# A change to a kernel

A Trainium2 kernel in raw Bass for eight cores. Each change is traced through the code before it is run; then its result is given, and at the end why.

## The inputs

The reference program's inputs, by name, type and shape, before any split over the cores:

~~~text
x: float32 [4, 1024, 512]
ctx_1024: float32 [4, 1024, 512]
L0_attn_Wq: float32 [512, 512]
L0_attn_Wk: float32 [512, 512]
L0_attn_Wv: float32 [512, 512]
L0_attn_Wo: float32 [512, 512]
L0_attn_bo: float32 [512]
L0_xattn_wq: float32 [512, 512]
L0_xattn_wk: float32 [512, 512]
L0_xattn_wv: float32 [512, 512]
L0_xattn_wo: float32 [512, 512]
L0_ffn_kernel: float32 [512, 512]
L0_ffn_bias: float32 [512]
L0_ffn_a: float32 [512, 16]
L0_ffn_b: float32 [16, 512]
~~~

## The kernel

This version passes the check below. Parts that the changes do not touch are left out, as marked.

~~~python
from contextlib import ExitStack
import numpy as np
import concourse.bass as bass
from concourse import mybir
F32 = mybir.dt.float32
F32R = mybir.dt.float32r
BF16 = mybir.dt.bfloat16
ALU = mybir.AluOpType
ACT = mybir.ActivationFunctionType
RED = bass.bass_isa.ReduceOp
AX = mybir.AxisListType.X
P = 128
D = 512
C = D // P
HEADS = 16
HD = D // HEADS
EPS = 1e-5
MASKED = -1.0e30
def mm3(pe, out, lhsT, rhs, first, last):
    (lh, ll), (rh, rl) = lhsT, rhs
    pe.matmul(out, lh, rh, start=first, stop=False)
    pe.matmul(out, lh, rl, start=False, stop=False)
    return pe.matmul(out, ll, rh, start=False, stop=last)
def transposes(pe, bank, src, ident):
    for i, s in enumerate(src):
        last = pe.transpose(bank[:, i * P:(i + 1) * P], s, ident)
    return last
def decoder(nc, x, cxT, Wq, Wk, WvT, Wo, bo, wqT, wkT, wvT, woT, w, bias, aT, b, ident_in, masks_in, out):
    N = x.shape[0]
    OWN = cxT.shape[1]
    T, TQ = N // P, OWN // P
    HALF = OWN // 2
    H = 4
    SCALE_LIN = float(1.0 / np.sqrt(np.float32(HD))) / D
    RANK = aT.shape[0]
    ROUND = 1.5 * 2.0 ** 23
    PAIRS = OWN // P
    R = P // 2
    U = R // 8
    NU = 2 * U
    K = 3 * HD
    FIRST = U + 2
    LAG = 2
    PT = U
    SCALE = float(np.float32(1.0) / np.sqrt(np.float32(HD)))
    qk = nc.dram_tensor("qk", (2, 2, D, OWN), F32, kind="Internal").ap()
    vd = nc.dram_tensor("vd", (OWN, D), F32, kind="Internal").ap()
    nmd = nc.dram_tensor("nmd", (2, 2, HEADS, U, 8), F32, kind="Internal").ap()
# ... lines 49 to 51 left out
    def sb(name, shape, dt=F32, at=ctx):
        used[at] = used.get(at, 0) + int(np.prod(shape[1:])) * (2 if dt is BF16 else 4)
        return at.enter_context(nc.sbuf_tensor(name, shape, dt))
    def pair(name, shape, at=ctx):
        return sb(name + "_hi", shape, F32R, at), sb(name + "_lo", shape, F32R, at)
    def sem(name):
        return nc.alloc_semaphore(name)
    def sems(name, n):
        return [sem(f"{name}{i}") for i in range(n)]
    with ctx:
        ps = ctx.enter_context(nc.psum_tensor("psum", [P, 8, 512], F32))
        xt = sb("xt", [P, TQ, D])
        h = sb("h", [P, H, D])
        eq = sb("eq", [P, 2, D])
        ident, identr, identb = sb("ident", [P, P]), sb("identr", [P, P], F32R), sb("identb", [P, P], BF16)
        bob = sb("bob", [P, D])
        maskf = [sb(f"maskf{i}", [P, HEADS, 8]) for i in range(2)]
        mask = [sb(f"mask{i}", [P, HEADS, 8], BF16) for i in range(2)]
        aTs, bs = sb("aT", [RANK, D]), sb("b", [RANK, D])
        bn, mv, rstd = sb("bn", [P, H, 6]), sb("mv", [P, H, 2]), sb("rstd", [P, H])
        power, spare, ones = sb("power", [P, 1]), sb("spare", [P, 1]), sb("ones", [P, HD])
        nmq, smq, rsq = (sb(n, [P, TQ]) for n in ("nmq", "smq", "rsq"))
        nmk, smk, rsk = (sb(n, [P, C]) for n in ("nmk", "smk", "rsk"))
        top, topall, step, inv = (sb(n, [P, 1]) for n in ("top", "topall", "step", "inv"))
        mx = sb("mx", [P, NU])
        nm = [sb(f"nm{i}", [P, P], F32R) for i in range(2)]
        nmt = [sb(f"nmt{i}", [2 * U, P], F32R) for i in range(2)]
        def over(*users):
            got, size = [], 0
            for user in users[:-1]:
                with ExitStack() as at:
                    got.append(user(at))
                    size = max(size, used[at])
            before = used[ctx]
            got.append(users[-1](ctx))
            if (rest := size - (used[ctx] - before)) > 0:
                sb(f"rest{before}", [P, rest // 4])
            return got
        xo, cT_hi, hT3 = over(
            lambda at: sb("xo", [P, T - TQ, D], F32, at),
            lambda at: sb("cT_hi", [P, C, OWN], F32R, at),
# ... lines 93 to 118 left out
        hT2 = M
        wq, (vt, oT, avs, o) = over(
            lambda at: pair("wq", [P, C, D], at),
            lambda at: ([sb(f"vt{i}", [P, NU, HD], F32, at) for i in range(PAIRS)], pair("oT", [P, C, P], at),
                        sb("avs", [P, C * R], F32, at), sb("o", [P, C, R], F32, at)))
# ... lines 124 to 127 left out
        qs, ks = [qs0, qs1, qs2, qs3], [ks0, ks1] + ks23
        wvl, wff = wq, wk
        wvT_s, wo_s = [a[:, :, :] for a in wk], [a[:, :, :] for a in qT]
        raw0, qg = over(lambda at: sb("raw0", [P, C, D], F32, at), lambda at: sb("qg", [P, NU, P], F32R, at))
        raw1, kg = over(lambda at: sb("raw1", [P, C, D], F32, at), lambda at: sb("kg", [P, NU, P], F32R, at))
        rows = [xt[:, t, :] for t in range(TQ)] + [xo[:, t, :] for t in range(T - TQ)]
        raw_q, raw_k = ek[:, :, 0:D], ek[:, :, D:2 * D]
        av = ps[:, 6, 0:256].rearrange("p (c r) -> p c r", c=C)
        av_s = avs[:, :].rearrange("p (c r) -> p c r", c=C)
        misc = ps[:, 7, :]
        den = misc[:, 0:C * R].rearrange("p (c r) -> p c r", c=C)
        den_last = ps[:, 0, 0:C * R].rearrange("p (c r) -> p c r", c=C)
        ld_id, ld_c, ld_vo, ld_x, ld_w = sem("ld_id"), sem("ld_c"), sems("ld_vo", C), sems("ld_x", T), sems("ld_w", 2)
        ld_ct, ld_xk, ld_xv, ld_xq, ld_xo, ld_f = (sem(n) for n in ("ld_ct", "ld_xk", "ld_xv", "ld_xq", "ld_xo", "ld_f"))
        ld_bb = sem("ld_bb")
        setup, setup_pool = sem("setup"), sem("setup_pool")
        vo_hi, v_lo, o_lo_w = sem("vo_hi"), sem("v_lo"), sem("o_lo_w")
        vo_pe, vow_hi, vow_lo = sem("vo_pe"), sem("vow_hi"), sem("vow_lo")
        w_hi, wq_lo, wq_lo_rest, wk_lo, wk_lo_rest = (
            sem(n) for n in ("w_hi", "wq_lo", "wq_lo_rest", "wk_lo", "wk_lo_rest"))
        ct_hi, ct_lo, ct_lo_rest, xv_lo_rest = sem("ct_hi"), sem("ct_lo"), sem("ct_lo_rest"), sem("xv_lo_rest")
        xk_hi, xk_lo, xv_hi, xv_lo, xq_hi, xq_lo, xo_hi, xo_lo = (
            sem(n) for n in ("xk_hi", "xk_lo", "xv_hi", "xv_lo", "xq_hi", "xq_lo", "xo_hi", "xo_lo"))
        bn_ready, var_eps, var_ready, rstd_ready, h_ready = (sem(n) for n in ("bn", "ve", "var", "rstd", "h_ready"))
        hn_hi, hn_lo, xb_done = sem("hn_hi"), sem("hn_lo"), sem("xb")
        hT_pe, hT_hi, hT_lo = sem("hT_pe"), sem("hT_hi"), sem("hT_lo")
        q_pe, q_max, q_exp = sem("q_pe"), sem("q_max"), sem("q_exp")
        qT_pe, qT_hi, qT_lo = sem("qT_pe"), sem("qT_hi"), sem("qT_lo")
        k_pe, k_max, k_exp = sem("k_pe"), sem("k_max"), sem("k_exp")
        kn_pe, kn_hi, kn_lo = sem("kn_pe"), sem("kn_hi"), sem("kn_lo")
        M_pe, M_hi, M_lo = sem("M_pe"), sem("M_hi"), sem("M_lo")
        rq_ready, rk_ready, c_scale = sem("rq"), sem("rk"), sem("c_scale")
        c_pe, c_hi, c_done = sem("c_pe"), sem("c_hi"), sem("c_done")
        o_pe, x1_done = sem("o_pe"), sem("x1_done")
        kp_pe, kp_hi, kp_lo, st_k = sem("kp_pe"), sem("kp_hi"), sem("kp_lo"), sems("st_k", 2)
        vp_pe, vp_out, st_v = sem("vp_pe"), sem("vp_out"), sems("st_v", TQ)
        qp_pe, qp_hi, qp_lo, st_q = sem("qp_pe"), sem("qp_hi"), sem("qp_lo"), sems("st_q", PAIRS)
        top_ready, all_ready, q_step, lora, ffn_whole, ffn_hi, ffn_lo = (
            sem(n) for n in ("top_r", "all_r", "q_step", "lora", "ffn_whole", "ffn_hi", "ffn_lo"))
        ld_ks, ld_qs, ld_v = sems("ld_ks", PAIRS), sems("ld_qs", PAIRS), sems("ld_v", PAIRS)
        g_pe, g_max = sem("g_pe"), sem("g_max")
        nm_hi, nm_lo, nm_pe, nm_t, nm_st = (sem(n) for n in ("nm_hi", "nm_lo", "nm_pe", "nm_t", "nm_st"))
        nm_ld = sems("nm_ld", 2)
        qg_done, kg_done = sem("qg_done"), sem("kg_done")
        t_pe, t_exp, a_pe = sem("t_pe"), sem("t_exp"), sem("a_pe")
# ... lines 173 to 179 left out
        def probs(k):
            w = R - 8 * (k % U)
            wide = R if w > R // 2 else R // 2
            return pt[k % PT][:, 0:HEADS * wide].rearrange("p (c r) -> p c r", c=HEADS)[:, :, 0:w]
        def parts(w):
            return [slice(0, 8), slice(8, 16)] if w > R // 2 else [slice(0, 16)]
        def banks(n, w):
            flat = ps[:, n:n + (2 if w > R // 2 else 1), :].rearrange("p a n -> p (a n)")
            return flat.rearrange("p (c r) -> p c r", c=HEADS)[:, :, 0:w]
        def scores(k):
            return banks(3 * (k % 2), 8 * (k % U + 1))
        def shifted(k):
            w = R - 8 * (k % U)
            return banks(3 * (k % 2) + (1 if w > R // 2 else 2), w)
        def turn_bank(n):
            return n % 2 if n < T else 2 + n % 2 if n < T + 2 else 4 + n % T if n < T + TQ else 4 if n == T + TQ + PAIRS - 2 else 7
        def qT_bank(t):
            return 5 + 2 * (t % 2)
        VO_ORDER = (1, 3, 0, 2)
        def k_banks(dc):
            n = (4, 6, 2, 4)[dc]
            return ps[:, n:n + 2, :]
        def halves(t):
            return (slice(0, D // 2), slice(D // 2, D)) if t == TQ - 1 else (slice(0, D),)
        def feed_bank(t, i):
            return ps[:, (3, 7, 1, 2)[t] + 3 * i, :]
        def y_bank(p):
            return ps[:, 7 if p < PAIRS - 1 else 3, :]
        def turned(n):
            if n < T:
                return [a[:, :, n * P:(n + 1) * P] for a in hT_v]
            if n < T + TQ:
                return [a[:, :, (n - T) * P:(n - T + 1) * P] for a in hT2]
            return [a[:, :, :] for a in hT3[n % 2]]
        sides = [("key", 0), ("low", 0), ("low", 1), ("low", 2), ("low", 3), ("key", 1), ("key", 2), ("key", 3)]
        def side(kind, i):
            return sides.index((kind, i)) % 2
        def val_bank(t):
            return (6, 7, 2, 5)[t]
        def q_bank(half, two):
            return ps[:, ((4, 5), (7, 6))[half][two], :].rearrange("p (c n) -> p c n", c=2)
        def first_chunks(eng, g, hl, q):
            quad = slice(HD * q, HD * (q + 1))
            eng.dma_start(qs[0][HD * g:HD * (g + 1), :, :].rearrange("d (c q) r -> d c q r", q=4)[:, :, q, :].bitcast(F32),
                          qres[hl][quad, :, 0:P].bitcast(F32)).then_inc(ld_qs[0], 16)
        @block.sync
        def _(sp):
            def load_vo(c):
                sp.dma_start(raw0[:, c, :], WvT[c * P:(c + 1) * P, :]).then_inc(ld_vo[c], 16)
                sp.dma_start(raw1[:, c, :], Wo[c * P:(c + 1) * P, :]).then_inc(ld_vo[c], 16)
            def load_x(t):
                sp.dma_start(rows[t], x[t * P:(t + 1) * P, :]).then_inc(ld_x[t], 16)
            def load_whole(dst, src, done):
                sp.dma_start(dst, src.rearrange("(c p) n -> p c n", p=P)).then_inc(done, 16)
# ... lines 234 to 240 left out
            load_x(2)
            load_whole(raw_q, Wq, ld_w[0])
            for t in range(3, T):
                load_x(t)
            load_whole(raw_k, Wk, ld_w[1])
            sp.dma_start(bob[:, :], bo.partition_broadcast(P)).then_inc(ld_c, 16)
            for i in range(2):
# ... lines 248 to 262 left out
            def store_k(g):
                sp.wait_ge(kp_lo, g + 1)
                for hl in range(2):
                    sp.dma_start(qk[1, hl, g * P:(g + 1) * P, :], kres[g % 2][hl][:, :].bitcast(F32)).then_inc(st_k[g % 2], 16)
            def store_q(p):
                sp.wait_ge(qp_lo, 2 * (p // 2 + 1))
                own = slice(p % 2 * P, (p % 2 + 1) * P)
                for hl in range(2):
                    sp.dma_start(qk[0, hl].rearrange("(c p) r -> p c r", p=P)[:, :, p * P:(p + 1) * P],
                                 qres[hl][:, :, own].bitcast(F32)).then_inc(st_q[p], 16)
            def store_v(t):
                sp.wait_ge(vp_out, t + 1)
                sp.dma_start(vd[t * P:(t + 1) * P, :], vals[:, t % 2, :]).then_inc(st_v[t], 16)
            def load_chunks(i, p):
                dst, done = ((qs, ld_qs), (ks, ld_ks))[i]
                for g in range(3):
                    hl = (0, 0, 1)[g] if i == 0 else (0, 1, 0)[g]
                    sp.dma_start(dst[p][HD * g:HD * (g + 1), :, :].bitcast(F32),
                                 qk[i, hl].rearrange("(c d) r -> d c r", d=HD)[:, :, p * P:(p + 1) * P]
                                 ).then_inc(done[p], 16)
            store_v(0)
            store_v(1)
            sp.wait_ge(xb_done, TQ)
            sp.dma_start(bob[:, :], bias.partition_broadcast(P)).then_inc(ld_bb, 16)
            store_k(0)
            sp.wait_ge(xq_lo, 1)
# ... lines 289 to 308 left out
            def maxima(p, hd):
                sp.wait_ge(nm_t, 2 * p + (hd + 1))
                if p > 0:
                    sp.wait_ge(nm_ld[hd], 16 * p)
                for hl in range(2):
                    sp.dma_start(nmd[hd, hl].rearrange("c u r -> u c r"), nmt[hd][U * hl:U * (hl + 1), :].bitcast(F32)
                                 .rearrange("u (c r) -> u c r", c=HEADS)).then_inc(nm_st, 16)
                sp.wait_ge(nm_st, 64 * p + 32 * (hd + 1))
                sp.dma_start(qs[p][K:K + 2, :, R * hd:R * (hd + 1)].bitcast(F32),
                             nmd[hd].rearrange("l c u r -> l c (u r)")).then_inc(nm_ld[hd], 16)
            def store_y(t):
                for i, cols in enumerate(halves(t)):
                    sp.wait_ge(f_done, t + 1 + i)
                    sp.dma_start(out[t * P:(t + 1) * P, cols], rows[t][:, cols]).then_inc(st_y[t], 16)
            def load_v(p):
                sp.dma_start(vt[p][:, :, :], vf[p * P * HEADS:(p + 1) * P * HEADS, :].rearrange(
                    "(t p) e -> p t e", p=P)).then_inc(ld_v[p], 16)
# ... lines 326 to 339 left out
            maxima(1, 1)
            load_chunks(1, 3)
            load_v(2)
            maxima(2, 0)
            load_v(3)
            for p in range(2, PAIRS):
                maxima(p, 1)
                if p + 1 < PAIRS:
                    maxima(p + 1, 0)
            for t in range(TQ):
                store_y(t)
            for t in range(TQ):
                sp.wait_ge(st_y[t], 16 * len(halves(t)))
        @block.gpsimd
        def _(pool):
            pool.memset(power[:, :], -0.5).then_inc(setup_pool, 1)
            pool.memset(ones[:, :], 1.0).then_inc(setup_pool, 1)
            pool.wait_ge(setup_pool, 2)
            def root(n):
                pool.wait_ge(var_ready, n + 1)
                pool.tensor_tensor(rstd[:, n % H:n % H + 1], mv[:, n % H, 1:2], power[:, :], ALU.pow
                                   ).then_inc(rstd_ready, 1)
            def low_wo(c):
                pool.wait_ge(vo_hi, 2 * c + 2)
                pool.tensor_tensor(wo_s[1][:, c, :], raw1[:, c, :], wo_s[0][:, c, :], ALU.subtract).then_inc(o_lo_w, 1)
            def low_wq(c):
                pool.wait_ge(w_hi, 1)
                pool.tensor_tensor(wq[1][:, c, :], raw_q[:, c, :], wq[0][:, c, :], ALU.subtract).then_inc(wq_lo, 1)
            def low_wk(c):
                pool.wait_ge(w_hi, 2)
                pool.tensor_tensor(wk[1][:, c, :], raw_k[:, c, :], wk[0][:, c, :], ALU.subtract).then_inc(wk_lo, 1)
            def low_rows(t):
                pool.wait_ge(hn_hi, t + 1)
                pool.tensor_tensor(hn[1][:, t, :], h[:, t % H, :], hn[0][:, t, :], ALU.subtract).then_inc(hn_lo, 1)
            def low_whole(dst, src, hi, done):
                pool.wait_ge(hi, 1)
                pool.tensor_tensor(dst[1], src, dst[0], ALU.subtract).then_inc(done, 1)
            low_wo(0)
            root(0)
            low_wo(1)
            root(1)
            low_wo(2)
            low_wo(3)
            root(2)
            low_rows(0)
            low_rows(1)
            root(3)
            low_wq(0)
            low_wq(1)
            root(4)
            low_rows(2)
            root(5)
            for t in range(3, T):
                low_rows(t)
                if t + 3 < T:
                    root(t + 3)
                if t - 3 < 3:
                    low_wk(t - 3)
            low_whole([a[:, 0:2, :] for a in cT], raw0[:, 0:2, :], ct_hi, ct_lo)
            low_whole([a[:, 0:2, :] for a in wvl], raw0[:, 0:2, :], xv_hi, xv_lo)
            pool.wait_ge(ld_c, 80)
            pool.wait_ge(h_ready, TQ)
            for t in range(TQ):
                pool.tensor_tensor(rows[t], rows[t], bob[:, :], ALU.add).then_inc(xb_done, 1)
            low_whole([a[:, :, :] for a in wk], raw1[:, :, :], xk_hi, xk_lo)
            pool.wait_ge(top_ready, 1)
            pool.partition_all_reduce(topall[:, :], top[:, :], P, RED.max).then_inc(all_ready, 1)
            low_whole(xq, raw1[:, :, :], xq_hi, xq_lo)
            root(T)
            root(T + 1)
# ... lines 410 to 431 left out
            def last_bias(t):
                pool.wait_ge(h_ready, T + TQ + t + 1)
                pool.tensor_tensor(rows[t], rows[t], bob[:, :], ALU.add).then_inc(xb2_done, 1)
            pool.wait_ge(ld_bb, 16)
            for p in range(PAIRS):
                for k in range(NU):
                    if p < PAIRS - 1:
                        unit(p, k)
                    if p > 0 and k == U + 2:
                        root(T + TQ + p - 1)
                    if p > 0 and k == U + 4:
                        last_bias(p - 1)
            root(T + TQ + TQ - 1)
            last_bias(TQ - 1)
        @block.vector
        def _(v):
            def stats(n, src):
                v.bn_stats(bn[:, n % H, :], src).then_inc(bn_ready, 1)
                v.wait_ge(bn_ready, n + 1)
                v.memset(spare[:, :], 0.0)
                v.bn_aggr(mv[:, n % H, :], bn[:, n % H, :]).then_inc(var_eps, 1)
                v.wait_ge(var_eps, n + 1)
                v.tensor_scalar(mv[:, n % H, 1:2], mv[:, n % H, 1:2], EPS, None, ALU.add).then_inc(var_ready, 1)
            def layernorm(n, src):
                if H <= n < T + H:
                    v.wait_ge(hn_lo, n - H + 1)
                v.wait_ge(rstd_ready, n + 1)
                v.tensor_scalar(h[:, n % H, :], src, mv[:, n % H, 0:1], rstd[:, n % H:n % H + 1],
                                ALU.subtract, ALU.mult).then_inc(h_ready, 1)
            def first_stats(t):
                v.wait_ge(ld_x[t], 16)
                stats(t, rows[t])
            def first_norm(t):
                layernorm(t, rows[t])
            def turn_low(n):
                v.wait_ge(hT_hi, n + 1)
                bank = ps[:, turn_bank(n), :].rearrange("p (c n) -> p c n", c=C)
                v.tensor_tensor(turned(n)[1], bank, turned(n)[0], ALU.subtract).then_inc(hT_lo, 1)
            def low_wv(c):
                v.wait_ge(vo_hi, 2 * c + 1)
                v.tensor_tensor(wvT_s[1][:, c, :], raw0[:, c, :], wvT_s[0][:, c, :], ALU.subtract).then_inc(v_lo, 1)
            low_wv(0)
            first_stats(0)
            low_wv(1)
            first_norm(0)
            first_stats(1)
            low_wv(2)
            low_wv(3)
            first_norm(1)
            first_stats(2)
            turn_low(0)
            first_norm(2)
            first_stats(3)
            v.wait_ge(w_hi, 1)
            v.tensor_tensor(wq[1][:, 2:C, :], raw_q[:, 2:C, :], wq[0][:, 2:C, :], ALU.subtract).then_inc(wq_lo_rest, 1)
            first_norm(3)
            turn_low(1)
            first_stats(4)
            turn_low(2)
            first_norm(4)
            first_stats(5)
            def q_max_of(t):
                v.wait_ge(q_pe, t + 1)
                v.tensor_reduce(nmq[:, t:t + 1], ps[:, 2 + t % 2, :], AX, ALU.max, negate=True).then_inc(q_max, 1)
            def qT_low(t):
                v.wait_ge(qT_hi, t + 1)
                bank = ps[:, qT_bank(t), :].rearrange("p (c n) -> p c n", c=C)
                v.tensor_tensor(qT[1][:, :, t * P:(t + 1) * P], bank, qT[0][:, :, t * P:(t + 1) * P],
                                ALU.subtract).then_inc(qT_lo, 1)
            for i in range(3, T):
                turn_low(i)
                if i + 2 < T:
                    first_norm(i + 2)
                if i + 3 < T:
                    first_stats(i + 3)
                if i - 3 < TQ:
                    q_max_of(i - 3)
                if i in (3, 4):
                    for f in ((1, 3), (0, 2))[i - 3]:
                        v.wait_ge(vow_hi, VO_ORDER.index(f) + 1)
                        v.tensor_tensor(wvo[1][:, f, :], ps[:, 4 + f, :], wvo[0][:, f, :], ALU.subtract).then_inc(vow_lo, 1)
                if i == 5:
                    v.wait_ge(w_hi, 2)
                    v.tensor_tensor(wk[1][:, 3:C, :], raw_k[:, 3:C, :], wk[0][:, 3:C, :], ALU.subtract).then_inc(wk_lo_rest, 1)
                if 0 <= i - 5:
                    qT_low(i - 5)
            def low_rest(dst, hi, done):
                v.wait_ge(hi, 1)
                v.tensor_tensor(dst[1][:, 2:C, :], raw0[:, 2:C, :], dst[0][:, 2:C, :], ALU.subtract).then_inc(done, 1)
            def k_max_of(dc):
                v.wait_ge(k_pe, dc + 1)
                v.tensor_reduce(nmk[:, dc:dc + 1], k_banks(dc), mybir.AxisListType.XY, ALU.max,
                                negate=True).then_inc(k_max, 1)
# ... lines 525 to 534 left out
            for hd in range(2):
                v.tensor_scalar(nm[hd][:, :], ident[:, :], 0.0, None, ALU.mult).then_inc(setup, 1)
            k_max_of(2)
            low_rest(wvl, xv_hi, xv_lo_rest)
            k_max_of(3)
            flat = raw0[:, :, :].rearrange("p c n -> p (c n)")
            def link(ins, n):
                ins.then_inc(q_step, 1)
                v.wait_ge(q_step, n)
            def quantize(i):
                if i == 0:
                    v.wait_ge(all_ready, 1)
                    link(v.tensor_scalar(step[:, :], topall[:, :], float(np.float32(1.0) / np.float32(7.0)), None,
                                         ALU.mult), 1)
                    link(v.reciprocal(inv[:, :], step[:, :]), 2)
                elif i == 1:
                    link(v.tensor_scalar(flat, flat, inv[:, :], ROUND, ALU.mult, ALU.add), 3)
                elif i == 2:
                    link(v.tensor_scalar(flat, flat, ROUND, 7.0, ALU.subtract, ALU.min), 4)
                else:
                    link(v.tensor_scalar(flat, flat, -8.0, None, ALU.max), 5)
            for t in range(T):
                v.wait_ge(kn_hi, t + 1)
                v.tensor_tensor(k_v[1][:, t, :], ps[:, t % 2, :], k_v[0][:, t, :], ALU.subtract).then_inc(kn_lo, 1)
                if t == 0:
# ... lines 560 to 563 left out
                    v.wait_ge(rk_ready, 1)
                    v.tensor_scalar(rsk[:, :], rsk[:, :], SCALE_LIN, None, ALU.mult).then_inc(c_scale, 1)
                if t == 3:
                    v.wait_ge(ld_f, 16)
# ... lines 568 to 573 left out
            def k_low(g):
                v.wait_ge(kp_hi, g + 1)
                v.tensor_tensor(kres[g % 2][1][:, :], ps[:, side("key", g), :], kres[g % 2][0][:, :], ALU.subtract
                                ).then_inc(kp_lo, 1)
            def dequantize(c):
                v.wait_ge(lora, c + 1)
                v.scalar_tensor_tensor(out=raw0[:, c, :], in0=raw0[:, c, :], scalar=step[:, 0:1],
                                       in1=ps[:, side("low", c), :], op0=ALU.mult, op1=ALU.add).then_inc(ffn_whole, 1)
            k_low(0)
            v.wait_ge(c_scale, 1)
            for dc in range(C):
                dequantize(dc)
                v.wait_ge(c_hi, dc + 1)
                v.scalar_tensor_tensor(out=c_v[1][:, dc, :], in0=ps[:, 6 + dc % 2, :], scalar=rsk[:, dc:dc + 1],
                                       in1=c_v[0][:, dc, :], op0=ALU.mult, op1=ALU.subtract).then_inc(c_done, 1)
            k_low(1)
            def first_residual(t):
                v.wait_ge(o_pe, t + 1)
                v.scalar_tensor_tensor(out=rows[t], in0=ps[:, 6 + t % 2, :], scalar=rsq[:, t:t + 1], in1=rows[t],
                                       op0=ALU.mult, op1=ALU.add).then_inc(x1_done, 1)
            def own_stats(t):
                v.wait_ge(x1_done, t + 1)
                stats(T + t, rows[t])
            def own_norm(t):
                layernorm(T + t, rows[t])
            def q_low(half, two):
                v.wait_ge(qp_hi, 2 * half + two + 1)
                own = slice(2 * two, 2 * two + 2)
                v.tensor_tensor(qres[1][:, own, :], q_bank(half, two), qres[0][:, own, :], ALU.subtract
                                ).then_inc(qp_lo, 1)
# ... lines 604 to 610 left out
            own_norm(1)
            turn_low(T)
            k_low(2)
            turn_low(T + 1)
            k_low(3)
            for two in range(2):
# ... lines 617 to 623 left out
            def first_pass(p, k):
                v.wait_ge(g_pe, p * NU + (k + 1))
                v.tensor_reduce(mx[:, k:k + 1], scores(k), mybir.AxisListType.XY, ALU.max,
                                negate=True).then_inc(g_max, 1)
            def negate(p, hd):
                v.wait_ge(g_max, p * NU + U * (hd + 1))
                if p > 0:
                    v.wait_ge(nm_pe, 2 * p + (hd - 1))
                m = mx[:, U * hd:U * (hd + 1)]
                v.tensor_copy(nm[hd][:, 0:U], m).then_inc(nm_hi, 1)
                v.wait_ge(nm_hi, 2 * p + (hd + 1))
                v.tensor_tensor(nm[hd][:, U:2 * U], m, nm[hd][:, 0:U], ALU.subtract).then_inc(nm_lo, 1)
            def invert(p, hd, half):
                v.wait_ge(den_pe, 2 * p + (hd + 1))
                own = slice(C // 2 * half, C // 2 * (half + 1))
                v.reciprocal(o[:, own, :], den[:, own, :]).then_inc(rec_done, 1)
            def normalize(p, hd):
                v.wait_ge(o_out, 2 * p + (hd + 1))
                v.wait_ge(rec_done, 2 * (2 * p + (hd + 1)))
                v.tensor_tensor(o[:, :, :], av_s, o[:, :, :], ALU.mult).then_inc(on_done, 1)
            def normalize_last():
                n = 2 * PAIRS
# ... lines 646 to 648 left out
                for c in range(C + 2):
# ... lines 650 to 653 left out
                    if 1 <= c <= C:
                        v.wait_ge(rec_done, 2 * (n - 1) + c)
                        v.tensor_tensor(o[:, c - 1, :], av_s[:, c - 1, :], o[:, c - 1, :], ALU.mult).then_inc(on_done, 1)
                    if c >= 2:
                        v.wait_ge(oh_hi, n + c - 2)
                        v.tensor_tensor(oT[1][:, c - 2, own], o[:, c - 2, :], oT[0][:, c - 2, own], ALU.subtract
                                        ).then_inc(oh_lo, 1)
            def first_sum(p, hd):
                k = U * hd
                v.wait_ge(t_exp, p * NU + k + 2)
                v.wait_ge(den_pe, 2 * p + (hd - 1))
                v.wait_ge(s_two, 2 * p + hd)
                v.tensor_tensor(total[hd][:, :, 8:R], probs(k)[:, :, 8:R], probs(k + 1), ALU.add).then_inc(s_two, 1)
            def more_sum(i):
                at = 8 * i
                v.wait_ge(t_exp, (PAIRS - 1) * NU + i + 1)
                if i > 2:
                    v.wait_ge(s_add_last, i - 2)
                else:
                    v.wait_ge(s_two, 2 * PAIRS - 1)
                out_ = total[0][:, :, at:R]
                v.tensor_tensor(out_, out_, probs(i), ALU.add).then_inc(s_add_last, 1)
            def low(p, hd):
                v.wait_ge(oh_hi, 2 * p + (hd + 1))
                own = slice(R * hd, R * (hd + 1))
                v.tensor_tensor(oT[1][:, :, own], o[:, :, :], oT[0][:, :, own], ALU.subtract).then_inc(oh_lo, 1)
            def output(p):
                v.wait_ge(y_pe, p + 1)
                v.tensor_tensor(rows[p], y_bank(p), rows[p], ALU.add).then_inc(y_done, 1)
            def last_stats(t):
                v.wait_ge(y_done, t + 1)
                stats(T + TQ + t, rows[t])
            def last_norm(t):
                layernorm(T + TQ + t, rows[t])
            def last_residual(t):
                v.wait_ge(xb2_done, t + 1)
                for i, cols in enumerate(halves(t)):
                    v.wait_ge(f_pe, t + 1 + i)
                    v.tensor_tensor(rows[t][:, cols], feed_bank(t, i)[:, cols], rows[t][:, cols], ALU.add).then_inc(f_done, 1)
            def turn(p, more):
                for slot in range(FIRST, FIRST + NU):
# ... lines 695 to 707 left out
                    if slot == NU + 3 and more == 0:
                        normalize_last()
                        last_residual(1)
                        turn_low(T + TQ + PAIRS - 2)
                    elif slot in (U + 3, NU + 3):
                        invert(p, slot // U - 1, 0)
# ... lines 714 to 718 left out
                    if p > 0:
# ... lines 720 to 723 left out
                        if slot == NU and more > 0:
                            turn_low(T + TQ + p - 1)
                        if slot == NU + 5 and more == 1:
                            last_residual(0)
            for k in range(NU):
                first_pass(0, k)
                if k in (1, 2):
                    turn_low(T + 1 + k)
                if k == U:
                    negate(0, 0)
# ... lines 734 to 743 left out
            last_stats(TQ - 1)
            last_norm(TQ - 1)
            turn_low(T + TQ + TQ - 1)
            last_residual(2)
            last_residual(TQ - 1)
        @block.scalar
        def _(act):
            def high_vo(c):
                act.wait_ge(ld_vo[c], 32)
                act.activation(wvT_s[0][:, c, :], raw0[:, c, :], ACT.Copy).then_inc(vo_hi, 1)
                act.activation(wo_s[0][:, c, :], raw1[:, c, :], ACT.Copy).then_inc(vo_hi, 1)
            def high_whole(dst, src, loaded, done):
                act.wait_ge(loaded, 16)
                act.activation(dst[0], src, ACT.Copy).then_inc(done, 1)
            def turn_high(n):
                act.wait_ge(hT_pe, n + 1)
                if n >= T + TQ + 2:
                    act.wait_ge(f_pe, n - (T + TQ) - 1)
                bank = ps[:, turn_bank(n), :].rearrange("p (c n) -> p c n", c=C)
                act.activation(turned(n)[0], bank, ACT.Copy).then_inc(hT_hi, 1)
            def rows_high(t):
                act.wait_ge(h_ready, t + 1)
                act.activation(hn[0][:, t, :], h[:, t % H, :], ACT.Copy).then_inc(hn_hi, 1)
            high_vo(0)
            high_vo(1)
            rows_high(0)
            high_vo(2)
            high_vo(3)
            turn_high(0)
            rows_high(1)
            high_whole([wq[0][:, :, :]], raw_q, ld_w[0], w_hi)
            turn_high(1)
            rows_high(2)
            turn_high(2)
            def q_exp_of(t):
                act.wait_ge(q_max, t + 1)
                if t >= 2:
                    act.wait_ge(qT_pe, t - 1)
                act.activation(eq[:, t % 2, :], ps[:, 2 + t % 2, :], ACT.Exp, bias=nmq[:, t:t + 1],
                               accum_out=smq[:, t:t + 1]).then_inc(q_exp, 1)
            def qT_high(t):
                act.wait_ge(qT_pe, t + 1)
                bank = ps[:, qT_bank(t), :].rearrange("p (c n) -> p c n", c=C)
                act.activation(qT[0][:, :, t * P:(t + 1) * P], bank, ACT.Copy).then_inc(qT_hi, 1)
            for i in range(3, T):
                turn_high(i)
                rows_high(i)
                if i == 3:
                    act.wait_ge(vo_pe, C)
                    for f in VO_ORDER:
                        act.activation(wvo[0][:, f, :], ps[:, 4 + f, :], ACT.Copy).then_inc(vow_hi, 1)
                    high_whole([wk[0][:, :, :]], raw_k, ld_w[1], w_hi)
                if i >= 4:
                    q_exp_of(i - 4)
                    qT_high(i - 4)
            def k_exp_of(dc):
                act.wait_ge(k_max, dc + 1)
                if dc == 0:
                    act.wait_ge(wk_lo, 3)
                    act.wait_ge(wk_lo_rest, 1)
                act.activation(ek[:, dc, :].rearrange("p (a n) -> p a n", a=2), k_banks(dc), ACT.Exp,
                               bias=nmk[:, dc:dc + 1], accum_out=smk[:, dc:dc + 1]).then_inc(k_exp, 1)
            act.wait_ge(h_ready, T)
            high_whole([cT[0][:, :, :]], raw0[:, :, :], ld_ct, ct_hi)
            k_exp_of(0)
            act.wait_ge(q_pe, TQ)
            high_whole([wvl[0][:, :, :]], raw0[:, :, :], ld_xv, xv_hi)
            k_exp_of(1)
            k_exp_of(2)
            k_exp_of(3)
            for t in range(T):
                act.wait_ge(kn_pe, t + 1)
                act.activation(k_v[0][:, t, :], ps[:, t % 2, :], ACT.Copy).then_inc(kn_hi, 1)
                if t == 1:
                    act.wait_ge(k_pe, C)
                    high_whole([wk[0][:, :, :]], raw1[:, :, :], ld_xk, xk_hi)
            for f in range(C):
                act.wait_ge(M_pe, f + 1)
                act.activation(M[0][:, f, :], ps[:, 2 + f, :], ACT.Copy).then_inc(M_hi, 1)
            def k_high(g):
                act.wait_ge(kp_pe, g + 1)
                if g >= 2:
                    act.wait_ge(st_k[g % 2], 32)
                act.activation(kres[g % 2][0][:, :], ps[:, side("key", g), :], ACT.Copy).then_inc(kp_hi, 1)
            def q_high(half, two):
                act.wait_ge(qp_pe, 2 * half + two + 1)
                if half == 1 and two == 0:
                    act.wait_ge(ld_qs[0], 16 * 12)
                    act.wait_ge(st_q[1], 32)
                act.activation(qres[0][:, 2 * two:2 * two + 2, :], q_bank(half, two), ACT.Copy).then_inc(qp_hi, 1)
            def v_copy(t):
                act.wait_ge(vp_pe, t + 1)
                if t >= 2:
                    act.wait_ge(st_v[t - 2], 16)
                act.activation(vals[:, t % 2, :], ps[:, val_bank(t), :], ACT.Copy).then_inc(vp_out, 1)
            v_copy(0)
            v_copy(1)
            high_whole([xq[0]], raw1[:, :, :], ld_xq, xq_hi)
            k_high(0)
            act.wait_ge(c_scale, 1)
            for dc in range(C):
                act.wait_ge(c_pe, dc + 1)
                act.activation(c_v[0][:, dc, :], ps[:, 6 + dc % 2, :], ACT.Copy, scale=rsk[:, dc:dc + 1]
                               ).then_inc(c_hi, 1)
            for g in range(1, 3):
                k_high(g)
            turn_high(T)
            turn_high(T + 1)
            k_high(3)
            act.wait_ge(ffn_whole, C)
# ... lines 854 to 859 left out
            def unit(p, k):
                n = p * NU + k
                act.wait_ge(t_pe, n + 1)
                if n >= PT:
# ... lines 864 to 868 left out
                    else:
                        act.wait_ge(s_add_last, k % U - 1)
                act.activation(probs(k), shifted(k), ACT.Exp, scale=SCALE).then_inc(t_exp, 1)
                if k % U == 1 and n // U < 2 * PAIRS - 1:
                    first_rows(p, k // U)
            def first_rows(p, hd):
                act.wait_ge(t_exp, p * NU + (U * hd + 1))
                if p > 0:
                    act.wait_ge(den_pe, 2 * p + (hd - 1))
                act.activation(total[hd][:, :, 0:8], probs(U * hd)[:, :, 0:8], ACT.Copy).then_inc(s_first, 1)
            def maxima(p, hd):
                act.wait_ge(nm_pe, 2 * p + (hd + 1))
                if p > 0:
                    act.wait_ge(nm_st, 64 * p + 32 * (hd - 1))
                act.activation(nmt[hd][:, :], misc[0:2 * U, 0:P], ACT.Copy).then_inc(nm_t, 1)
            def gather(p, hd, loaded, done, before, dst, src, order):
                act.wait_ge(loaded[p], 16 * 12 if p == 0 and loaded is ld_qs else 48)
                if p > 0:
                    act.wait_ge(before, p * NU - NU + U * (hd + 1))
                out_ = dst[0:K, U * hd:U * (hd + 1), :].rearrange(order, c=HEADS)
                in_ = src[p][0:K, :, R * hd:R * (hd + 1)].rearrange("p c (u r) -> p u c r", u=U)
                act.activation(out_, in_.bitcast(F32), ACT.Copy).then_inc(done, 1)
            def gather_q(p, hd):
                gather(p, hd, ld_qs, qg_done, g_pe, qg, qs, "p u (c r) -> p u c r")
            def gather_k(p, hd):
                gather(p, hd, ld_ks, kg_done, t_pe, kg, ks, "p u (r c) -> p u c r")
            def high(p, hd):
                own = slice(R * hd, R * (hd + 1))
                if 2 * p + hd < 2 * PAIRS - 1:
                    act.wait_ge(on_done, 2 * p + (hd + 1))
                    act.activation(oT[0][:, :, own], o[:, :, :], ACT.Copy).then_inc(oh_hi, 1)
                else:
                    for c in range(C):
                        act.wait_ge(on_done, 2 * p + (hd + 1) + c)
                        act.activation(oT[0][:, c, own], o[:, c, :], ACT.Copy).then_inc(oh_hi, 1)
            def values_out(p, hd):
                act.wait_ge(a_pe, p * NU + U * (hd + 1))
                if 2 * p + hd > 0:
                    act.wait_ge(on_done, 2 * p + hd)
                act.activation(avs[:, :], av.rearrange("p c r -> p (c r)"), ACT.Copy).then_inc(o_out, 1)
            def turn(p, more):
                for slot in range(FIRST, FIRST + NU):
# ... lines 911 to 914 left out
                    if slot == NU and 0 < p < PAIRS - 1:
                        turn_high(T + TQ + p - 1)
                    if slot == NU + 1 and more >= 1:
                        maxima(p + 1, 1)
# ... lines 919 to 922 left out
                    if slot == NU + 4 and more == 0:
                        turn_high(T + TQ + PAIRS - 2)
                    if slot in (U + 5, NU + 5) and more >= 2:
                        gather_q(p + 2, slot // U - 1)
# ... lines 927 to 930 left out
            v_copy(2)
            turn_high(T + 2)
            turn_high(T + 3)
            gather_q(0, 1)
            act.wait_ge(o_pe, TQ)
            high_whole([wxo[0][:, :, :]], raw1[:, :, :], ld_xo, xo_hi)
            v_copy(3)
            q_high(1, 0)
# ... lines 939 to 957 left out
            for p in range(PAIRS):
                turn(p, min(2, PAIRS - 1 - p))
            turn_high(T + TQ + TQ - 1)
        @block.tensor
        def _(pe):
# ... lines 963 to 975 left out
            def turn_rows(n):
                pe.wait_ge(h_ready, n + 1)
                if 2 <= n < T + TQ:
                    pe.wait_ge(hT_lo, n - 1)
                transposes(pe, ps[:, turn_bank(n), :], [h[:, n % H, c * P:(c + 1) * P] for c in range(C)],
                           ident[:, :]).then_inc(hT_pe, 1)
            def q_product(t):
                pe.wait_ge(hT_lo, t + 1)
                if t >= 2:
                    pe.wait_ge(q_exp, t - 1)
                for c in range(C):
# ... lines 987 to 991 left out
                    last = mm3(pe, ps[:, 2 + t % 2, :], [a[:, c, t * P:(t + 1) * P] for a in hT_v],
                               [a[:, c, :] for a in wq], c == 0, c == C - 1)
                last.then_inc(q_pe, 1)
            def q_transposes(t):
                pe.wait_ge(q_exp, t + 1)
                if t == 0:
                    pe.wait_ge(vow_lo, 2)
                if t >= 2:
                    pe.wait_ge(qT_lo, t - 1)
                transposes(pe, ps[:, qT_bank(t), :], [eq[:, t % 2, c * P:(c + 1) * P] for c in range(C)],
                           ident[:, :]).then_inc(qT_pe, 1)
# ... lines 1003 to 1031 left out
            def vals_of(t, chunks=range(C)):
                if t == 0:
                    for done in (ct_lo, ct_lo_rest, xv_lo, xv_lo_rest):
                        pe.wait_ge(done, 1)
                    pe.wait_ge(k_exp, 2)
                if t == 3:
                    pe.wait_ge(qp_lo, 2)
                for c in chunks:
                    last = mm3(pe, ps[:, val_bank(t), :], [a[:, c, t * P:(t + 1) * P] for a in cT],
                               [a[:, c, :] for a in wvl], c == 0, c == C - 1)
                if C - 1 in chunks:
                    last.then_inc(vp_pe, 1)
# ... lines 1044 to 1060 left out
            for i in range(T + 1):
# ... lines 1062 to 1068 left out
                if i >= 1:
                    t = i - 1
                    if t == 0:
                        pe.wait_ge(q_exp, TQ)
                        pe.wait_ge(hn_lo, T)
                    pe.wait_ge(kn_lo, t + 1)
                    for f in range(C):
# ... lines 1076 to 1079 left out
            def side_free(kind, i):
                at = sides.index((kind, i))
                if at >= 2:
                    kind, i = sides[at - 2]
                    pe.wait_ge(kp_lo if kind == "key" else ffn_whole, i + 1)
            def keys(g):
                side_free("key", g)
                if g == 0:
                    pe.wait_ge(xk_lo, 1)
                    pe.wait_ge(ct_lo, 1)
                for c in range(C):
                    last = mm3(pe, ps[:, side("key", g), :], [a[:, c, g * P:(g + 1) * P] for a in wk],
                               [a[:, c, :] for a in cT], c == 0, c == C - 1)
                last.then_inc(kp_pe, 1)
            def low_rank(c):
                side_free("low", c)
                if c == 0:
                    pe.wait_ge(ld_c, 80)
                pe.matmul(ps[:, side("low", c), :], aTs[:, c * P:(c + 1) * P], bs[:, :], start=True, stop=True).then_inc(lora, 1)
# ... lines 1099 to 1111 left out
            def context(dc):
                if dc < 2:
                    pe.wait_ge(vp_out, dc + 1)
                if dc >= 2:
                    pe.wait_ge(c_done, dc - 1)
                for f in range(C):
                    if dc == 0:
                        pe.wait_ge(M_lo, f + 1)
                    last = mm3(pe, ps[:, 6 + dc % 2, :], [a[:, f, dc * P:(dc + 1) * P] for a in M],
                               [a[:, f, :] for a in wvo], f == 0, f == C - 1)
                last.then_inc(c_pe, 1)
            def mixed(t):
                if t == 0:
                    pe.wait_ge(c_done, C - 1)
                if t >= 2:
                    pe.wait_ge(x1_done, t - 1)
                for dc in range(C):
                    if t == 0:
                        pe.wait_ge(c_done, dc + 1)
                    last = mm3(pe, ps[:, 6 + t % 2, :], [a[:, dc, t * P:(t + 1) * P] for a in qT],
                               [a[:, dc, :] for a in c_v], dc == 0, dc == C - 1)
                last.then_inc(o_pe, 1)
# ... lines 1134 to 1169 left out
            def first_mask(k):
                w_, out_ = 8 * (k % U + 1), scores(k)
                for cs in parts(w_):
                    last = pe.matmul(out_[:, cs, w_ - 8:w_], identb[:, :], mask[0][:, cs, :], start=False, stop=True)
                last.then_inc(g_pe, 1)
# ... lines 1175 to 1192 left out
            def second_mask(k):
                out_ = shifted(k)
                for cs in parts(R - 8 * (k % U)):
                    last = pe.matmul(out_[:, cs, 0:8], identb[:, :], mask[1][:, cs, :], start=False, stop=True)
                last.then_inc(t_pe, 1)
            def value_units(slot):
                return (slot - LAG - 1, slot - LAG) if slot % 2 == 1 and slot > LAG else ()
# ... lines 1200 to 1248 left out
            def output(p, c):
                if p == PAIRS - 1:
                    pe.wait_ge(oh_lo, 2 * p + 2 + c)
                elif c == 0:
                    pe.wait_ge(oh_lo, 2 * p + 2)
                last = mm3(pe, y_bank(p), [t[:, c, :] for t in oT], [t[:, c, :] for t in wxo], c == 0, c == C - 1)
                if c == C - 1:
                    last.then_inc(y_pe, 1)
            def feed(t):
                pe.wait_ge(hT_lo, T + TQ + t + 1)
                if t == 0:
                    pe.wait_ge(ffn_lo, 1)
                    pe.wait_ge(g_max, PAIRS * NU)
                if t == 1:
                    pe.wait_ge(on_done, 2 * PAIRS - 1)
                for i, cols in enumerate(halves(t)):
                    for c in range(C):
                        last = mm3(pe, feed_bank(t, i)[:, cols], [a[:, c, :] for a in hT3[(T + TQ + t) % 2]],
                                   [a[:, c, cols] for a in wff], c == 0, c == C - 1)
                    last.then_inc(f_pe, 1)
# ... lines 1269 to 1296 left out
            QUERIES = (4, 5, 6, 7, 9, 10, 11, 12)
# ... lines 1298 to 1325 left out
def masks():
    c, r = np.divmod(np.arange(P), 8)
    own = np.arange(HEADS)[:, None] + HEADS * np.arange(8)[None, :]
    keys_after = np.where(own[None] <= (HEADS * r + c)[:, None, None], 0.0, MASKED)
    queries_before = np.where(np.arange(P)[:, None, None] <= own[None], 0.0, MASKED)
    return np.stack([keys_after, queries_before]).astype(np.float32)
_INS = ['x', 'ctx_1024', 'L0_attn_Wq', 'L0_attn_Wk', 'L0_attn_Wv', 'L0_attn_Wo', 'L0_attn_bo', 'L0_xattn_wq',
        'L0_xattn_wk', 'L0_xattn_wv', 'L0_xattn_wo', 'L0_ffn_kernel', 'L0_ffn_bias', 'L0_ffn_a', 'L0_ffn_b']
_TRANSPOSED = ('L0_attn_Wv', 'L0_xattn_wq', 'L0_xattn_wk', 'L0_xattn_wv', 'L0_xattn_wo', 'L0_ffn_a')
CORES = 8
def kernel(**inputs):
# ... lines 1337 to 1340 left out
    def add(name, a):
        arrays[f"in_{name}_dram"] = a
        args.append(nc.dram_tensor(f"in_{name}_dram", a.shape, mybir.dt.from_np(a.dtype), kind="ExternalInput").ap())
    B, N, _ = np.shape(inputs["x"])
    OWN = B * N // CORES
# ... lines 1346 to 1353 left out
        add(name, np.ascontiguousarray(a.T if name in _TRANSPOSED else a))
    add("ident", np.eye(P, dtype=np.float32))
    add("masks", masks())
    args.append(nc.dram_tensor("out_0_dram", (OWN, D), F32, kind="ExternalOutput").ap())
# ... lines 1358 to 1362 left out
~~~

## The check

Each version is built for the chip and then run in the instruction-level simulator with its race detector on. The run must end, and the outputs must be finite and agree with the reference within bounds. A version can fail by a data race, a semaphore race, a deadlock, NaN or inf, wrong values, a read of memory that it has not written, or a refusal by the build. The simulator fills memory that was never written with NaN and refuses most reads of bytes that still belong to an earlier tile. The race detector takes semaphore waits and drains, with what follows from them, as order. Queue order serves between TensorE's matmuls and transposes, except in the row-tile case below; on another engine it does not order a compute instruction's write after an earlier compute instruction's read, whatever the distance. It also counts as data races, when nothing orders them, two engines on one PSUM bank and 32-partition quadrant, reads included; two matmuls from different row tiles of one tiling mode into one bank and quadrant; and two Pool instructions in which different Q7 cores both read or both write the same 16 partitions, the cores being counted from each operand's start partition. A wait on an engine's compute instruction covers its earlier compute instructions. Most reads of SBUF or PSUM bytes last written under another tensor's name are refused, padding included.

## Change 1, to the kernel above

~~~diff
--- before.py
+++ after.py
@@ -69,6 +69,7 @@
         mask = [sb(f"mask{i}", [P, HEADS, 8], BF16) for i in range(2)]
         aTs, bs = sb("aT", [RANK, D]), sb("b", [RANK, D])
         bn, mv, rstd = sb("bn", [P, H, 6]), sb("mv", [P, H, 2]), sb("rstd", [P, H])
+        shift = sb("shift", [P, H])
         power, spare, ones = sb("power", [P, 1]), sb("spare", [P, 1]), sb("ones", [P, HD])
         nmq, smq, rsq = (sb(n, [P, TQ]) for n in ("nmq", "smq", "rsq"))
         nmk, smk, rsk = (sb(n, [P, C]) for n in ("nmk", "smk", "rsk"))
@@ -149,6 +150,7 @@
         xk_hi, xk_lo, xv_hi, xv_lo, xq_hi, xq_lo, xo_hi, xo_lo = (
             sem(n) for n in ("xk_hi", "xk_lo", "xv_hi", "xv_lo", "xq_hi", "xq_lo", "xo_hi", "xo_lo"))
         bn_ready, var_eps, var_ready, rstd_ready, h_ready = (sem(n) for n in ("bn", "ve", "var", "rstd", "h_ready"))
+        shift_ready = sem("shift_ready")
         hn_hi, hn_lo, xb_done = sem("hn_hi"), sem("hn_lo"), sem("xb")
         hT_pe, hT_hi, hT_lo = sem("hT_pe"), sem("hT_hi"), sem("hT_lo")
         q_pe, q_max, q_exp = sem("q_pe"), sem("q_max"), sem("q_exp")
@@ -357,6 +359,8 @@
             pool.wait_ge(setup_pool, 2)
             def root(n):
                 pool.wait_ge(var_ready, n + 1)
+                if H <= n < T + H:
+                    pool.wait_ge(h_ready, n - H + 1)
                 pool.tensor_tensor(rstd[:, n % H:n % H + 1], mv[:, n % H, 1:2], power[:, :], ALU.pow
                                    ).then_inc(rstd_ready, 1)
             def low_wo(c):
@@ -382,10 +386,10 @@
             low_wo(3)
             root(2)
             low_rows(0)
-            low_rows(1)
             root(3)
             low_wq(0)
             low_wq(1)
+            low_rows(1)
             root(4)
             low_rows(2)
             root(5)
@@ -453,7 +457,7 @@
                 v.wait_ge(var_eps, n + 1)
                 v.tensor_scalar(mv[:, n % H, 1:2], mv[:, n % H, 1:2], EPS, None, ALU.add).then_inc(var_ready, 1)
             def layernorm(n, src):
-                if H <= n < T + H:
+                if n < T + H:
                     v.wait_ge(hn_lo, n - H + 1)
                 v.wait_ge(rstd_ready, n + 1)
                 v.tensor_scalar(h[:, n % H, :], src, mv[:, n % H, 0:1], rstd[:, n % H:n % H + 1],
@@ -461,8 +465,12 @@
             def first_stats(t):
                 v.wait_ge(ld_x[t], 16)
                 stats(t, rows[t])
-            def first_norm(t):
-                layernorm(t, rows[t])
+            def first_shift(t):
+                v.wait_ge(rstd_ready, t + 1)
+                if t >= H:
+                    v.wait_ge(h_ready, t - H + 1)
+                v.tensor_scalar(shift[:, t % H:t % H + 1], mv[:, t % H, 0:1], rstd[:, t % H:t % H + 1], -1.0,
+                                ALU.mult, ALU.mult).then_inc(shift_ready, 1)
             def turn_low(n):
                 v.wait_ge(hT_hi, n + 1)
                 bank = ps[:, turn_bank(n), :].rearrange("p (c n) -> p c n", c=C)
@@ -472,23 +480,23 @@
                 v.tensor_tensor(wvT_s[1][:, c, :], raw0[:, c, :], wvT_s[0][:, c, :], ALU.subtract).then_inc(v_lo, 1)
             low_wv(0)
             first_stats(0)
+            first_shift(0)
             low_wv(1)
-            first_norm(0)
             first_stats(1)
+            first_shift(1)
             low_wv(2)
             low_wv(3)
-            first_norm(1)
             first_stats(2)
             turn_low(0)
-            first_norm(2)
+            first_shift(2)
             first_stats(3)
+            first_shift(3)
+            turn_low(1)
             v.wait_ge(w_hi, 1)
             v.tensor_tensor(wq[1][:, 2:C, :], raw_q[:, 2:C, :], wq[0][:, 2:C, :], ALU.subtract).then_inc(wq_lo_rest, 1)
-            first_norm(3)
-            turn_low(1)
             first_stats(4)
+            first_shift(4)
             turn_low(2)
-            first_norm(4)
             first_stats(5)
             def q_max_of(t):
                 v.wait_ge(q_pe, t + 1)
@@ -501,7 +509,7 @@
             for i in range(3, T):
                 turn_low(i)
                 if i + 2 < T:
-                    first_norm(i + 2)
+                    first_shift(i + 2)
                 if i + 3 < T:
                     first_stats(i + 3)
                 if i - 3 < TQ:
@@ -761,20 +769,31 @@
                     act.wait_ge(f_pe, n - (T + TQ) - 1)
                 bank = ps[:, turn_bank(n), :].rearrange("p (c n) -> p c n", c=C)
                 act.activation(turned(n)[0], bank, ACT.Copy).then_inc(hT_hi, 1)
+            def first_norm(t):
+                act.wait_ge(shift_ready, t + 1)
+                if t >= H:
+                    act.wait_ge(hn_lo, t - H + 1)
+                    act.wait_ge(hT_pe, t - H + 1)
+                act.activation(h[:, t % H, :], rows[t], ACT.Identity, bias=shift[:, t % H:t % H + 1],
+                               scale=rstd[:, t % H:t % H + 1]).then_inc(h_ready, 1)
             def rows_high(t):
                 act.wait_ge(h_ready, t + 1)
                 act.activation(hn[0][:, t, :], h[:, t % H, :], ACT.Copy).then_inc(hn_hi, 1)
             high_vo(0)
             high_vo(1)
+            first_norm(0)
+            high_vo(2)
+            first_norm(1)
+            turn_high(0)
+            high_vo(3)
             rows_high(0)
-            high_vo(2)
-            high_vo(3)
-            turn_high(0)
+            first_norm(2)
+            turn_high(1)
+            high_whole([wq[0][:, :, :]], raw_q, ld_w[0], w_hi)
+            first_norm(3)
             rows_high(1)
-            high_whole([wq[0][:, :, :]], raw_q, ld_w[0], w_hi)
-            turn_high(1)
+            turn_high(2)
             rows_high(2)
-            turn_high(2)
             def q_exp_of(t):
                 act.wait_ge(q_max, t + 1)
                 if t >= 2:
@@ -786,6 +805,8 @@
                 bank = ps[:, qT_bank(t), :].rearrange("p (c n) -> p c n", c=C)
                 act.activation(qT[0][:, :, t * P:(t + 1) * P], bank, ACT.Copy).then_inc(qT_hi, 1)
             for i in range(3, T):
+                if i + 1 < T:
+                    first_norm(i + 1)
                 turn_high(i)
                 rows_high(i)
                 if i == 3:
~~~

### Trace

**1. Hunks in order.**
- New SBUF `shift` [P, H], 16 bytes per partition.
- New semaphore `shift_ready`.
- Pool `root(n)` gains `wait_ge(h_ready, n - H + 1)` for H <= n < T + H, before its write of `rstd[:, n % H]`.
- Pool moves `low_rows(1)` after `low_wq(1)`.
- `layernorm` condition becomes `n < T + H`.
- `first_norm` leaves Vector; `first_shift` writes `shift` from `mv` and `rstd`.
- The Vector opening and loop call `first_shift`; `turn_low(1)` moves before the wq remainder.
- Scalar gets `first_norm`, which writes `h` and increments `h_ready`.
- Scalar's opening is reordered: `high_vo(3)` now follows `turn_high(0)`.
- The Scalar loop starts with `first_norm(i + 1)`.

The printed indices fix TQ = 4 and H = 4. T follows from the per-core shape of x, which comes from left-out lines; T = 8 is used below.

**2. Does the new condition in `layernorm` wait for something impossible?** Its remaining callers are `own_norm` (n = T + t) and `last_norm` (n = T + TQ + t). For n = 8..11 the waits are `hn_lo` 5..8, as before. For n >= 12 neither form waits. No behaviour changes.

**3. Operands.** `first_shift` takes `rstd` as a [P,1] pointer and -1.0 as an immediate, output fp32 in SBUF. The result is -mean*rstd. `ACT.Identity` takes scale and bias as per-partition pointers. The Trainium skill's page on ScalarE states fma(x, scale, bias) with one rounding, so the output is x*rstd - mean*rstd, equal to (x-mean)*rstd up to fp32 rounding. All rows of `shift` are written under that name before being read: `act.wait_ge(shift_ready, t + 1)`. Its growth is 16 bytes. The printed semaphores, with the hidden ones allowed for, stay below the 256 on the core, of which some are reserved.

**4. Can `rstd` be overwritten while Scalar still reads it?** Scalar's `first_norm(0)` reads slot 0, and `root(4)` writes it. `root(4)` waits `h_ready` 1, which is the completion of `first_norm(0)`. Vector's `first_shift(0)` also reads it; `var_ready` 5 comes from stats(4), issued after that shift, and a wait covers earlier instructions. Middle trip: `root(7)` waits `h_ready` 4. Last: `root(11)` waits `h_ready` 8. From n = 12 the previous reader is Vector's `layernorm(8)`, covered by `var_ready` 13. Ordered throughout.

**5. `mv` and `shift` reuse.** stats(4) rewrites `mv` slot 0, which `first_shift(0)` reads on the same queue. Queue order alone is not enough, but `v.wait_ge(bn_ready, 5)` follows the later bn_stats and covers the shift. Pool's read in `root(0)` is covered by the shift's `rstd_ready` 1. The same holds for slot 3: stats(7) in trip i = 4 follows `first_shift(6)`, and `first_shift(3)` is far earlier. `shift` slot t%4 is rewritten only after `h_ready` t-3, the completion of `first_norm(t-4)`.

**6. `h` reuse, now written by Scalar.** `first_norm(4)` waits `hn_lo` 1 and `hT_pe` 1. The first covers Pool's read in `low_rows(0)` and, through `hn_hi`, Scalar's own `rows_high(0)`. The second covers the transposes, and through their `h_ready` wait also the previous write. At t = 7 the values are 4 and 4. Both retired guards on Vector (`turn_low` before the norm) are thus replaced. `own_norm(0)` then overwrites Scalar's slot 0 after `x1_done`, which follows from `o_pe` and the whole context chain; TensorE waited `hn_lo` T there.

**7. Who else relied on `h_ready` meaning "Vector finished"?** Pool's bias add on `rows[0..3]` waits `h_ready` 4: `first_norm(3)` waited `shift_ready` 4, which covers stats(0..3). Scalar's cT write over `xo` waits `h_ready` T: `first_norm(7)` waited `shift_ready` 8, covering stats(7), while Scalar's own reads of `xo` are complete with that wait. `rows[t]` in `first_norm` was loaded under `ld_x[t]`, waited on Vector before `shift_ready`. Closed.

**8. Two engines now increment `h_ready`.** Scalar makes 1..8, Vector 9 onward. Vector's ninth follows `x1_done` 1, behind `o_pe`; that product needs the context product, which needs M from all T row blocks, behind `pe.wait_ge(hn_lo, T)`. `hn_lo` 8 follows `rows_high(7)`, which waited `h_ready` 8. No wait can be met by a mixture.

**9. Opening, run for a cycle.**
- Scalar: vo(0), vo(1) give `vo_hi` 4. `first_norm(0)` needs shift 1: Vector `low_wv(0)`, stats(0), `root(0)` behind `low_wo(0)`. Met.
- vo(2), then `first_norm(1)` needs shift 2: `low_wv(1)` wants 3, `root(1)` is behind `low_wo(1)` wanting 4. Met.
- `turn_high(0)` needs `hT_pe` 1. `turn_rows(0)` needs only `h_ready` 1, but TensorE's opening order and `weights_vo` are left out. A weight product that needs chunk 3 ahead of `turn_rows(0)` would close a cycle, because `high_vo(3)` now comes later; no printed line shows such an order.
- vo(3) gives 8: `low_wv(3)` wants 7, `low_wo(3)` wants 8, then `root(2)`. Vector's `turn_low(0)` has `hT_hi` 1. `first_norm(2)` passes.
- `turn_high(1)`, wq high (`w_hi` 1). `root(3)` is behind `low_rows(0)`, whose `hn_hi` 1 comes from `rows_high(0)`. `first_norm(3)` passes.
- `low_rows(1)` wants `hn_hi` 2. Scalar's `rows_high(1)` follows `first_norm(3)`, which needs `root(3)`, placed before `low_rows(1)`. The Pool move is consistent with this; in the old place it would have been a cycle.

**10. Loop, i = 3.** `first_norm(4)`: shift 5 needs `root(4)`, with `hn_hi` 2, `var_ready` 5, `h_ready` 1. stats(4) is behind `turn_low(1)` and `w_hi` 1. All available. `turn_high(3)` needs `turn_rows(3)`: `h_ready` 4, `hT_lo` 2. Met. Then `vo_pe` C.

**11. i = 4 to 7.** `first_norm(5)` needs `first_shift(5)`, behind `turn_low(3)` (`hT_hi` 4) and `root(5)` (behind `low_rows(2)`, `hn_hi` 3). Met. `first_norm(6)` needs `root(6)`, behind `low_rows(3)`, with `h_ready` 3; stats(6) is in Vector trip 3. Vector trip 3 then wants `vow_hi` 1 and 2, given by Scalar in its trip 3. `first_norm(7)` needs `root(7)`: `hn_hi` 5, `h_ready` 4, both from Scalar's trip 4 or earlier. At i = 7 there is no norm.
Was `h_ready` 6 formerly earlier relative to `vo_pe`? Yes: it now comes after Scalar's `vo_pe` wait. Only a hidden TensorE order with `turn_rows(5)` ahead of the vo products would break; the printed lines do not show it.

**12. PSUM.** `turn_low(n)` still waits `hT_hi`, and `turn_rows(n)` waits `hT_lo` n-1, so the two banks alternate with no two engines together. Moving `turn_low(1)` earlier only releases `turn_rows(3)` sooner.

**13. Weighing.** No printed access lacks an order and no printed wait lacks a producer. The riskiest new access is Scalar's write of `h[:, t % H, :]`, closed by `act.wait_ge(hn_lo, t - H + 1)` with `act.wait_ge(hT_pe, t - H + 1)`. The remaining risk is a deadlock through TensorE's unseen opening order. The forecast is a pass.

Verdict before the run: it passes the check (chance of passing: 73 in 100).

### Result

The version passed the check. It also gave the right result on a Trainium2 chip.

## Why change 1 passed

A near version deadlocked:

~~~text
DeadlockException: Deadlock detected!
simulate(): machine quiescent with 20 timeline(s) still parked — deadlock:
  core 0 I-1114: parked on SemWait { wait: SyncWait { sync_type: semaphore, id: 153, ant_name: Some("shift_ready"), wait_mode: sem_ge_imm, wait_value: Some(4), wait_reg: None }, receive_overhead_ns: 8 }
  core 0 I-1752: parked on SemWait { wait: SyncWait { sync_type: semaphore, id: 152, ant_name: Some("h_ready"), wait_mode: sem_ge_imm, wait_value: Some(4), wait_reg: None }, receive_overhead_ns: 12 }
[cut]
~~~

From that version to this one:

~~~diff
--- before.py
+++ after.py
@@ -387,8 +387,8 @@
             root(2)
             low_rows(0)
-            low_rows(1)
             root(3)
             low_wq(0)
             low_wq(1)
+            low_rows(1)
             root(4)
             low_rows(2)
~~~

The case turns on engines that run their queues in order. The opening could most easily have broken at `first_norm(3)` on Scalar.

That call stands ahead of `rows_high(1)` and waits `shift_ready` 4. The fourth count comes from Vector's `first_shift(3)`, which waits `rstd_ready` 4, and `root(3)` on Pool gives that. In this version Pool reaches `root(3)` after `low_rows(0)`, which needs only `hn_hi` 1 from `rows_high(0)`, already ahead of `first_norm(3)`. `low_rows(1)` is placed after `root(3)`, `low_wq(0)` and `low_wq(1)`, and those two need only `w_hi` 1, also given before `first_norm(3)`.

The near version has `low_rows(1)` before `root(3)`. Its `pool.wait_ge(hn_hi, t + 1)` wants 2, which only `rows_high(1)`, behind `first_norm(3)`, can give, so the ring closes. The message shows a wait on `shift_ready` 4, which only Scalar's `first_norm(3)` makes, and one on `h_ready` 4, likely TensorE's `turn_rows(3)` waiting for that norm. The other parked waits are cut. The deciding rule comes from the code's wait values and queue order. The message agrees with it.

The trace in hindsight. The forecast was right. Step 9 decided it: it ran the opening, named the ring through `root(3)`, and said of the earlier position of `low_rows(1)` that it "would have been a cycle". The near run confirms that. Steps 9 and 11 left TensorE's unseen opening order open, with `weights_vo` against `turn_rows(0)` and the vo products against `turn_rows(5)`. The pass settles both for this version. T = 8 rested on left-out lines, and so did the semaphore total in step 3, which the accepted build settles.

To carry over. To carry over: when a producer moves to another engine's in-order queue, walk each helper's waits in queue order: a consumer such as `low_rows(1)` must not stand ahead of an instruction (`root(3)`) that its own producer's queue still needs ahead of that producer (`rows_high(1)`, behind `first_norm(3)`).
